# A change to a kernel

A Trainium2 kernel in raw Bass. Each change is traced through the code before it is run; then its result is given, and at the end why.

## The inputs

From the reference program:

~~~python
kernel_name = 'mk_flamingo_gated_d1_seqx_r2_0164e8'
~~~

The reference program's inputs, by name, type and shape:

~~~text
x: float32 [4, 2048, 512]
ctx_768: float32 [4, 77, 384]
g_xattn: float32 [1]
g_ffn: float32 [1]
L0_xattn_Wq: float32 [512, 1024]
L0_xattn_Wk: float32 [384, 1024]
L0_xattn_Wv: float32 [384, 1024]
L0_xattn_Wo: float32 [1024, 512]
L0_xattn_bo: float32 [512]
L0_ffn_W: float32 [8, 512, 512]
L0_ffn_b: float32 [8, 512]
L0_ffn_logits: float32 [8]
L0_ffn_u: float32 [8]
~~~

## The kernel

This version passes the check below. Parts that the changes do not touch are left out, as marked.

~~~python
from contextlib import ExitStack
import concourse.bass as bass
from concourse import mybir
ALU = mybir.AluOpType
ACT = mybir.ActivationFunctionType
AX = mybir.AxisListType
F32 = mybir.dt.float32
F16 = mybir.dt.float16
U32 = mybir.dt.uint32
P = 128
HEADS = 16
DH = 64
# ... lines 13 to 18 left out
def flamingo_layer(nc, x, ctx_in, g_xattn, g_ffn, wq, wk, wv, wo, bo, ffn_w, ffn_b, logits, u, out):
    B, SQ, D = x.shape
# ... lines 21 to 24 left out
    KT = D // P
# ... lines 26 to 28 left out
    NQ = SQ // P
# ... lines 30 to 42 left out
    HB = 512 // J
    BANKS = [(h, min(h + HB, HEADS)) for h in range(0, HEADS, HB)]
    NT = B * NQ
    RING = 2 * B
    FIRST = 6
    LOOPS = (NT - 2 - FIRST) // RING
    HD = D // 2
    PAIRS = NT // 2 - 2
    PRODUCTS = 7
    assert B == 4 and D == 512 and len(BANKS) == 3 and (NT - 2 - FIRST) % RING == 0
    with ExitStack() as stack:
# ... lines 54 to 64 left out
        fold_area = sb("fold_area", [P, KT * A_WORDS])
        a_split = [fold_area[:, k * A_WORDS:(k + 1) * A_WORDS].bitcast(F16).rearrange("p (s b n) -> p s b n", s=2, b=B) for k in range(KT)]
        c = Carve(fold_area)
        wo_raw = c.take(HP * D).rearrange("p (h n) -> p h n", h=HP)
# ... lines 69 to 78 left out
        wq_raw = c.take(KT * ID).rearrange("p (k n) -> p k n", k=KT)
        assert c.at <= 4 * A_WORDS
        MAIN_WORDS = B * 2 * MAIN * D // 2
        vw_area = sb("vw_area", [P, MAIN_WORDS + KT * B * SIDE // 2])
        vw = vw_area[:, 0:MAIN_WORDS].bitcast(F16).rearrange("p (b s c n) -> p b s c n", b=B, s=2, c=MAIN)
        vw_side = vw_area[:, MAIN_WORDS:].bitcast(F16).rearrange("p (t b c n) -> p t b c n", t=KT, b=B, c=4)
        assert KT * B * SIDE // 2 <= MAIN_WORDS // B
        sides = vw_area[:, (B - 1) * MAIN_WORDS // B:MAIN_WORDS].bitcast(F16).rearrange("p (t b n) -> p t b n", t=KT, b=B)
        work = sb("work", [P, 16592])
        def at(start, words):
            return work[:, start:start + words]
        xr = at(0, RING * D).rearrange("p (r n) -> p r n", r=RING)
        vT = at(D, HP * BJ).rearrange("p (h n) -> p h n", h=HP)
        c = Carve(work)
        c.at = RING * D
        xT = c.take(D)
        bo_split = xT.bitcast(F16).rearrange("p (s n) -> p s n", s=2)
        xT = xT.bitcast(F16).rearrange("p (s k n) -> p s k n", s=2, k=KT)
        room_b = c.take(D)
        xs = c.take(D).bitcast(F16).rearrange("p (s n) -> p s n", s=2)
        folds = c.at
        probs = c.take(HJ)
        xn_late = at(folds - HD, D)
        ps = c.take(KEYS // 2).bitcast(F16)
        pT = c.take(KEYS // 2).bitcast(F16).rearrange("p (c n) -> p c n", n=P)
        wf_split = c.take(PRODUCTS * D).bitcast(F16).rearrange("p (m s k n) -> p m s k n", m=PRODUCTS, s=2, k=2)
        x2T_at = c.at
        x2T = c.take(PRODUCTS * HD).bitcast(F16)
        x2s = c.take(D).bitcast(F16)
        room_a = c.take(D)
        room_c = c.take(HD)
# ... lines 110 to 116 stand in the diff
        wf_sum = [room.rearrange("p (k n) -> p k n", k=2) for room in (xr[:, RING - 2, :], xr[:, RING - 1, :], room_b)]
        c = Carve(work)
        c.at = folds
        kT = c.take(HP * BJ).rearrange("p (h n) -> p h n", h=HP)
        wqT = c.take(HP * D).rearrange("p (h n) -> p h n", h=HP)
        k_stage = [c.take(2 * BJ).rearrange("p (e n) -> p e n", e=2),
                   at(D + HP * BJ, 2 * BJ).rearrange("p (e n) -> p e n", e=2)]
        assert c.at <= x2T_at and D + HP * BJ + 2 * BJ <= RING * D
        free = x2T_at + KT * D
        v_stage = [at(start, 2 * D).rearrange("p (e n) -> p e n", e=2) for start in (x2T_at, free)]
        side_stage = [at(start, B * HEADS * REST).rearrange("p (b n) -> p b n", b=B) for start in (x2T_at + 2 * D, free)]
        assert free + 2 * D <= 16592 - D and 2 * D + B * HEADS * REST <= KT * D
        pick_area = sb("pick_area", [P, 88])
        pick, pick_idx = pick_area[0:1, 0:80], pick_area[0:1, 80:88].bitcast(U32)
        cst = sb("cst", [P, 32])
        stats = sb("stats", [P, 64])
        red = sb("red", [P, 64])
        VV, WO, KK, WQ, WF = range(5)
        FROM = [0, 6, 11, 16, 19]
        PARTS = [5, 4, 4, 2, 1]
        amax, top, pow2, rcp = red[:, 24:29], red[:, 29:34], red[:, 34:39], red[:, 39:44]
        scale_v, scale_q, scale_f, back_o = red[:, 44:45], red[:, 45:46], red[:, 46:47], red[:, 47:48]
# ... lines 139 to 155 left out
        wf_loaded, small_loaded, gates_loaded, bias_loaded = (
            sem("wf_loaded"), sem("small_loaded"), sem("gates_loaded"), sem("bias_loaded"))
# ... lines 158 to 170 left out
        wf_hi, wf_lo = sem("wf_hi"), sem("wf_lo")
# ... lines 172 to 176 left out
        k_staged, k_stage_hi, k_stage_lo = sem("k_staged"), sem("k_stage_hi"), sem("k_stage_lo")
# ... lines 178 to 182 left out
        x_loaded = [sem(f"x_loaded{r}") for r in range(RING)]
        turn_due = sem("turn_due")
        out_stored = [sem(f"out_stored{r}") for r in range(RING)]
        x_stats, x_var, ve1_ready, x_rstd, xn_ready = (
            sem("x_stats"), sem("x_var"), sem("ve1_ready"), sem("x_rstd"), sem("xn_ready"))
        x_hi, x_lo, xT_turned = sem("x_hi"), sem("x_lo"), sem("xT_turned")
        s_done, mx_ready, nmx_ready, exp_done = sem("s_done"), sem("mx_ready"), sem("nmx_ready"), sem("exp_done")
        rsum_ready, p_ready, p_hi, p_lo, pT_turned, pad_zeroed = (
            sem("rsum_ready"), sem("p_ready"), sem("p_hi"), sem("p_lo"), sem("pT_turned"), sem("pad_zeroed"))
# ... lines 192 to 197 left out
        def tile(o, m, lag):
            return o + (m + lag) // RING, (m + lag) % RING
        def valid(o):
            return not isinstance(o, int) or 0 <= o < NT // RING
        def nth(o, m, per=1):
            return o * (RING * per) + m * per
        def nth_pair(o, m, per=1):
            return o * (RING // 2 * per) + m // 2 * per
        def number(o, m):
            return o * RING + m if isinstance(o, int) else None
        def is_tile(o, m, *n):
            return number(o, m) in n
        def positive(o, m, back):
            return not isinstance(o, int) or o * RING + m - back >= 0
        def paired(o, m):
            return not isinstance(o, int) or 0 <= o * RING + m < 2 * PAIRS
        def alone(o, m):
            return isinstance(o, int) and 2 * PAIRS <= o * RING + m < NT
        def rows_of(o, m):
            return m % B, bass.ds((o * 2 + m // B) * P, P)
        GROUPS = 4
        def group_place(g):
            start = 2 * g * 2 * HD
            count = 1 if g == 3 else 2
            return x2T[:, start:start + count * 2 * HD].rearrange("p (s j k n) -> p s j k n", s=2, j=count, k=2)
        def group_stage(g):
            return x2s[:, 0:2 * (HD if g == 3 else D)].rearrange("p (s n) -> p s n", s=2)
        def operand(i):
            g, j = ((0, 0), (0, 1), (2, 0), (1, 0), (3, 0), (1, 1), (2, 1))[i]
            return group_place(g)[:, :, j]
        LONE = {2 * PAIRS: (0, 6), 2 * PAIRS + 1: (1, 7), 2 * PAIRS + 2: (2, 5), 2 * PAIRS + 3: (0, 0)}
        def lone_place(n):
            return group_place(LONE[n][0])
        def lone_bank(n):
            return banks[:, LONE[n][1], :]
        def groups_before(n):
            return GROUPS * PAIRS + n - 2 * PAIRS
        AS_LOADED, AS_SUMMED = (0, 1, 6), (4, 3, 2, 5)
        def xn_place(o, m):
            return room_b if is_tile(o, m, 0, 1) else xn_late
        def xT_place(o, m):
            return xT_second if is_tile(o, m, 1) else xT
# ... lines 240 to 246 stand in the diff
            return pT_last if is_tile(o, m, NT - 1) else pT
        def s_bank(m, k):
            h0, h1 = BANKS[k]
            return banks[:, (3 * m + k) % S_BANKS, 0:(h1 - h0) * J]
        def steps(eng, step):
            for n in range(FIRST):
                step(0, n)
            with eng.Fori(0, LOOPS) as o:
                for n in range(RING):
                    step(*tile(o, FIRST, n))
            for n in range(FIRST + LOOPS * RING, NT + 2):
                step(*tile(0, 0, n))
        UNITS = KT * HP
        VALUES = B * FOURS
        ROUND = [0, 4, 6, 2]
        STAGED_VALUES = [3, 6, 9, 12, 14]
        STAGED_KEYS = [3, 7, 11, 15, 19, 23, 25]
        V_PIECES = [(0, 2), (2, 4), (4, 8)]
        V_GROUPS = [(0, 2), (2, 4), (4, 6), (6, 7), (7, 8)]
        PROJECT, REMAINDER, VALUE, SPREAD, TURN, KEY, PASS = range(7)
        VISITS = [(PROJECT, 0), (PROJECT, 1), (PROJECT, 2), (REMAINDER, 0), (VALUE, 0), (PROJECT, 3), (REMAINDER, 1), (VALUE, 1),
                  (SPREAD, 0), (TURN, 0), (REMAINDER, 2), (VALUE, 2), (REMAINDER, 3), (KEY, 0), (KEY, 1), (VALUE, 3), (TURN, 1),
# ... lines 269 to 283 left out
        def key_unit(v):
            return (1 + v % 2, v // 2) if v < 2 * HP else ((v // HP + 1) % KT, v % HP)
# ... lines 286 to 289 left out
        def key_staged(v):
            return v in STAGED_KEYS
# ... lines 292 to 307 left out
        def probs_of(h0, h1):
            first = (h0 * J - BANKS[2][0] * J) % HJ
# ... lines 310 to 319 left out
        def _(sp):
# ... lines 321 to 327 left out
            sp.dma_start(room_b, bo.rearrange("(a n) -> a n", a=1).to_broadcast([P, D])).then_inc(bo_loaded, 16)
            for n in range(4):
                rows = slice(n * HP // 4, (n + 1) * HP // 4)
                sp.dma_start(wo_raw[:, rows, :], wo.rearrange("(h p) n -> p h n", p=P)[:, rows, :]).then_inc(wo_loaded[n], 16)
            for n in range(2):
                cols = slice(n * ID // 2, (n + 1) * ID // 2)
                sp.dma_start(wk_raw[:, :, cols], wk.rearrange("(k p) n -> p k n", p=P)[:, :, cols]).then_inc(wk_loaded[n], 16)
            sp.wait_ge(idx_ready, 1)
            op = sp.value_load(pick_idx[0:1, 0:1], min_val=0, max_val=NOPS - 1)
            sp.dma_start(wf_raw, ffn_w[bass.ds(op, 1), :, :].rearrange("o (k p) n -> p (o k) n", p=P)).then_inc(wf_loaded, 16)
            for n in range(2):
                rows = slice(n * KT // 2, (n + 1) * KT // 2)
                sp.dma_start(wq_raw[:, rows, :], wq.rearrange("(k p) n -> p k n", p=P)[:, rows, :]).then_inc(wq_loaded[n], 16)
            sp.dma_start(xr[:, 0, :], x[0, 0:P, :]).then_inc(x_loaded[0], 16)
            def due(semaphore, count):
                sp.wait_ge(semaphore, count)
                sp.sem_inc(turn_due, 1)
            def turn_x(o1, m1):
                due(x_lo, nth(o1, m1) + 1)
                if positive(o1, m1, 1) and not is_tile(o1, m1, 1):
                    due(s_done, nth(o1, m1, len(BANKS)))
                sp.dma_start_transpose(xT_place(o1, m1).rearrange("p s k n -> p (s k) n"),
                                       xs.rearrange("p s n -> p (s n)")).then_inc(xT_turned, 16)
# ... lines 351 to 358 stand in the diff
                sp.dma_start_transpose(group_place(g).rearrange("p s j k n -> p (s j k) n"),
                                       group_stage(g).rearrange("p s n -> p (s n)")).then_inc(x2T_turned, 16)
            sp.wait_ge(pads_set, 1)
            for t in range(KT):
                sp.wait_ge(side_lo, 4 * (t + 1))
                sp.dma_start_transpose(vw_side[:, t].rearrange("p b c n -> p (b c) n"),
                                       sides[:, t].rearrange("p b n -> p (b n)")).then_inc(side_turned, 16)
            sp.wait_ge(bo_ready, 3)
            sp.wait_ge(side_turned, 16 * KT)
            for b in range(B):
                for s in range(2):
                    sp.dma_start(vw_side[TAIL + TH:TAIL + TH + 1, :, b, 2 * s + 1, :],
                                 bo_split[0:1, s, :].rearrange("p (t n) -> p t n", t=KT)).then_inc(bo_set, 16)
            sp.wait_ge(v_folded, 4 * VALUES)
            sp.dma_start(xr[:, 1, :], x[1, 0:P, :]).then_inc(x_loaded[1], 16)
            sp.wait_ge(bo_set, 16 * 2 * B)
            turn_x(0, 0)
            sp.wait_ge(v_stage_lo, len(STAGED_VALUES))
            sp.wait_ge(side_lo, 4 * KT)
            sp.dma_start(wf_raw, ffn_w[bass.ds(op, 1), :, :].rearrange("o (k p) n -> p (o k) n", p=P)).then_inc(wf_again, 16)
            sp.wait_ge(k_stage_lo, key_staged_before(UNITS))
            turn_x(0, 1)
            def step(o, m):
                o1, m1 = tile(o, m, 1)
                if m % 2 == 0:
                    ended, ended_next = tile(o, m, -6), tile(o, m, -5)
                    if valid(ended[0]) and paired(*ended):
                        sp.wait_ge(f_added, nth_pair(*ended, PRODUCTS) + PRODUCTS)
                        for tile_done in (ended, ended_next):
                            batch, rows = rows_of(*tile_done)
                            sp.dma_start(out[batch, rows, :], xr[:, tile_done[1], :]).then_inc(out_stored[tile_done[1]], 16)
                    pair = tile(o, m, -4)
                    if valid(pair[0]) and paired(*pair):
# ... lines 392 to 395 left out
                    for lag in (2, 3):
                        ol, ml = tile(o, m, lag)
                        if valid(ol):
                            load_x(ol, ml)
                    if valid(o1) and not is_tile(o, m, 0):
                        turn_x(o1, m1)
                    if valid(pair[0]) and paired(*pair):
                        due(x2_lo, nth_pair(*pair, GROUPS) + 4)
                        turn_group(3)
                else:
                    pair = tile(o, m, -3)
                    if valid(pair[0]) and paired(*pair):
                        due(x2_lo, nth_pair(*pair, GROUPS) + 1)
                        if positive(*pair, 2):
                            due(f_done, nth_pair(*pair, PRODUCTS) - PRODUCTS + 2)
                        turn_group(0)
                    if is_tile(*pair, 2 * PAIRS):
                        turn_lone(2 * PAIRS)
                    if valid(o1):
                        turn_x(o1, m1)
                    if valid(pair[0]) and paired(*pair):
                        due(x2_lo, nth_pair(*pair, GROUPS) + 2)
                        if positive(*pair, 2):
                            due(f_done, nth_pair(*pair, PRODUCTS) - PRODUCTS + 6)
                        turn_group(1)
                    if is_tile(*pair, 2 * PAIRS):
                        turn_lone(2 * PAIRS + 1)
                if valid(o):
                    turned = probs_place(o, m)
# ... lines 425 to 434 stand in the diff
                            sp.dma_start_transpose(turned[:, s * NC:s * NC + EARLY, :],
                                                   ps[:, s * LOW:s * LOW + EARLY * P]).then_inc(pT_parts[s], 16)
                    due(p_tail, nth(o, m) + 1)
                    if early:
                        sp.dma_start_transpose(turned[:, EARLY:NC, :], ps[:, EARLY * P:LOW]).then_inc(pT_parts[2], 16)
# ... lines 440 to 445 stand in the diff
                    turn_lone(NT - 1)
                    store_lone(2 * PAIRS)
                    store_lone(2 * PAIRS + 1)
                    store_lone(NT - 2)
                    store_lone(NT - 1)
            def turn_lone(n):
                place, stage = lone_place(n), group_stage(0)
                due(x2_hi, groups_before(n) + 1)
                due(f_done, PRODUCTS * (PAIRS - 1) + {0: 2, 1: 6, 2: PRODUCTS, 3: PRODUCTS + 1}[n - 2 * PAIRS])
                sp.dma_start_transpose(place[:, 0].rearrange("p j k n -> p (j k) n"), stage[:, 0, :]).then_inc(x2T_high, 16)
                due(x2_lo, groups_before(n) + 1)
                sp.dma_start_transpose(place[:, 1].rearrange("p j k n -> p (j k) n"), stage[:, 1, :]).then_inc(x2T_turned, 16)
            def store_lone(n):
                o, m = tile(0, 0, n)
                batch, rows = rows_of(o, m)
                sp.wait_ge(out_ready, n - 2 * PAIRS + 1)
                sp.dma_start(out[batch, rows, :], xr[:, m, :]).then_inc(out_stored[m], 16)
            steps(sp, step)
            for r in range(RING):
                sp.wait_ge(out_stored[r], 16 * (NT // RING))
        @block.gpsimd
        def _(pool):
# ... lines 468 to 471 left out
            pool.dma_start(gate_in[:, 0:1], g_xattn.rearrange("(a n) -> a n", a=1).to_broadcast([P, 1])).then_inc(gates_loaded, 16)
            pool.dma_start(gate_in[:, 1:2], g_ffn.rearrange("(a n) -> a n", a=1).to_broadcast([P, 1])).then_inc(gates_loaded, 16)
# ... lines 474 to 504 left out
            def key_split(v):
                k, h = key_unit(v)
                n = key_staged_before(v)
                value = pair_of_stage(k_stage[n % 2])
                pool.wait_ge(k_staged, n + 1)
                nc.gpsimd.tensor_copy(pair_of_heads(k, 0, h), value).then_inc(k_stage_hi, 1)
                pool.wait_ge(k_stage_hi, n + 1)
                nc.gpsimd.tensor_tensor(pair_of_heads(k, 1, h), value, pair_of_heads(k, 0, h), ALU.subtract).then_inc(k_stage_lo, 1)
            for kind, n in VISITS:
                if kind == REMAINDER:
                    side_split(n)
                if kind == VALUE and staged(n):
                    value_split(n)
                if kind == KEY and key_staged(n):
                    key_split(n)
                if (kind, n) == (REMAINDER, 1):
                    x_scale(0, 0)
                if (kind, n) == (KEY, 24):
                    x_scale(0, 1)
            pool.wait_ge(a_done, 2 * UNITS)
            both = ps.rearrange("p (s n) -> p s n", s=2)
            nc.gpsimd.memset(both[:, :, BODY + TAIL + TH:LOW], 0.0).then_inc(pad_zeroed, 1)
            pool.wait_ge(pad_zeroed, 1)
            nc.gpsimd.memset(both[:, :, BODY + TAIL + TH:BODY + TAIL + TH + 1], 2.0 ** PROB_BITS).then_inc(pad_zeroed, 1)
            def weights_summed():
# ... lines 530 to 540 stand in the diff
                nc.gpsimd.tensor_tensor(t4, b21, t2, ALU.subtract).then_inc(wf_summed, 1)
            def step(o, m):
                on, mn = tile(o, m, 2)
                o2, m2 = tile(o, m, -2)
                if valid(o2):
                    pool.wait_ge(x2_var, nth(o2, m2) + 1)
                    nc.gpsimd.tensor_tensor(ve2, mv2[:, 1:2], eps, ALU.add).then_inc(ve2_ready, 1)
                    pool.wait_ge(ve2_ready, nth(o2, m2) + 1)
                    nc.gpsimd.tensor_tensor(rstd2, ve2, neg_half, ALU.pow).then_inc(x2_rstd, 1)
                if valid(o2):
                    pool.wait_ge(x2n_ready, nth(o2, m2) + 1)
                if valid(o2) and m % 2 == 1 and paired(o2, m2):
                    pair = nth_pair(o2, m2, GROUPS)
                    left, right = slice(0, HD), slice(HD, D)
                    if positive(o2, m2, 2):
                        pool.wait_ge(x2_lo, pair)
                    nc.gpsimd.tensor_tensor(room_c, room_b[:, left], room_b[:, right], ALU.add).then_inc(x2_summed, 1)
                    pool.wait_ge(x2_summed, pair + 1)
                    nc.gpsimd.tensor_tensor(room_b[:, left], room_a[:, left], room_b[:, left], ALU.subtract).then_inc(x2_summed, 1)
                    pool.wait_ge(x2_summed, pair + 2)
                    pool.wait_ge(x2_lo, pair + 1)
                    nc.gpsimd.tensor_tensor(room_a[:, left], room_c, room_a[:, left], ALU.subtract).then_inc(x2_summed, 1)
                    pool.wait_ge(x2_summed, pair + 3)
                    nc.gpsimd.tensor_tensor(room_a[:, right], room_a[:, right], room_a[:, left], ALU.subtract).then_inc(x2_summed, 1)
                if valid(o2):
                    if is_tile(o2, m2, 0):
                        pool.wait_ge(bias_ready, 1)
# ... lines 568 to 577 stand in the diff
            for b in range(B):
                act.wait_ge(ctxT_done, b + 1)
                nc.scalar.copy(ctxT[:, :, b * J:(b + 1) * J],
                               banks[:, b, 0:CT * J].rearrange("p (k n) -> p k n", k=CT)).then_inc(ctxT_copied, 1)
            act.wait_ge(small_loaded, 32)
            act.wait_ge(pick_step, 2)
            nc.scalar.activation(pick[0:1, 24:32], pick[0:1, 16:24], ACT.Exp, accum_out=pick[0:1, 32:33]).then_inc(pick_step, 1)
            act.wait_ge(pick_step, 3)
            nc.scalar.activation(pick[0:1, 33:34], pick[0:1, 32:33], ACT.Ln).then_inc(pick_step, 1)
            nc.scalar.activation(pick[0:1, 40:48], pick[0:1, 8:16], ACT.Ln).then_inc(pick_step, 1)
            act.wait_ge(pick_step, 5)
            nc.scalar.activation(pick[0:1, 48:56], pick[0:1, 40:48], ACT.Ln, scale=-1.0).then_inc(pick_step, 1)
            act.wait_ge(gates_loaded, 32)
            nc.scalar.activation(gates, gate_in, ACT.Tanh).then_inc(gate_ready, 1)
            def x_normalized(o1, m1):
                act.wait_ge(x_rstd, nth(o1, m1, 2) + 2)
                if not is_tile(o1, m1, 0, 1):
                    act.wait_ge(xT_turned, nth(o1, m1, 16))
                    act.wait_ge(p_lo, nth(o1, m1, 4) - 4)
                nc.scalar.activation(xn_place(o1, m1), xr[:, m1, :], ACT.Identity, bias=nm1, scale=rstd1).then_inc(xn_ready, 1)
            def x_high(o1, m1):
                act.wait_ge(xn_ready, nth(o1, m1) + 1)
                if positive(o1, m1, 1):
                    act.wait_ge(xT_turned, nth(o1, m1, 16))
                nc.scalar.activation(xs[:, 0, :], xn_place(o1, m1), ACT.Copy, scale=2.0 ** XN_BITS).then_inc(x_hi, 1)
# ... lines 603 to 623 left out
            def value_high(n):
                first = pair_of(VALUE, n)
                act.wait_ge(v_folded, 4 * (n + 1))
                if n >= VALUES - FOURS:
                    act.wait_ge(side_turned, 16 * KT)
                if staged(n):
                    m = staged_before(n)
                    if m == 1:
                        act.wait_ge(side_lo, 4 * KT)
# ... lines 633 to 637 left out
            def key_high(v):
# ... lines 639 to 641 left out
                if key_staged(v):
                    n = key_staged_before(v)
                    if n >= 2:
                        act.wait_ge(k_stage_lo, n - 1)
# ... lines 646 to 660 left out
                if kind == KEY:
                    key_high(n)
                if kind == TURN and n % 2 == 1:
                    copy_q(n)
                if (kind, n) == (VALUE, 2):
                    x_normalized(0, 0)
                if (kind, n) == (REMAINDER, 3):
                    x_high(0, 0)
            act.wait_ge(exp_scale_ready, 2)
            def exponentials(o, m, k):
                h0, h1 = BANKS[k]
                act.wait_ge(nmx_ready, nth(o, m, len(BANKS)) + k + 1)
                o1, m1 = tile(o, m, 1)
                if k == 2 and valid(o1):
                    act.wait_ge(x_lo, nth(o1, m1) + 1)
                for h in range(h0, h1):
                    nc.scalar.activation(probs_of(h, h + 1), s_bank(m, k)[:, (h - h0) * J:(h - h0 + 1) * J], ACT.Exp,
                                         bias=nmx[:, h:h + 1], scale=exp_scale, accum_out=sums[:, h:h + 1]).then_inc(exp_done, 1)
            def probs_high(o, m, n):
                h0, h1 = heads_of(PIECES[n])
                act.wait_ge(p_ready, nth(o, m, 2) + n + 1)
                if not positive(o, m, 1):
# ... lines 683 to 691 stand in the diff
                nc.scalar.activation(by_rest(ps[:, MAIN * P + h0 * REST:MAIN * P + h1 * REST]), values[:, :, CORE:J], ACT.Copy,
                                     scale=2.0 ** PROB_BITS).then_inc(p_hi, 1)
            def group_high(g, value):
                nc.scalar.activation(group_stage(g)[:, 0, :], value, ACT.Copy, scale=2.0 ** XN_BITS).then_inc(x2_hi, 1)
            def group_high_of(o, m, g):
                if positive(o, m, 2) or g > 0:
                    act.wait_ge(x2T_turned, nth_pair(o, m, 16 * GROUPS) + 16 * g)
                if g == 0:
                    act.wait_ge(x2n_ready, nth(o, m) + 1)
                    if is_tile(o, m, 0):
                        act.wait_ge(wf_lo, PRODUCTS)
                    group_high(0, room_a)
                elif g == 1:
                    act.wait_ge(x2n_ready, nth(o, m) + 2)
                    act.wait_ge(x2_summed, nth_pair(o, m, GROUPS) + 2)
                    group_high(1, room_b)
                elif g == 2:
                    act.wait_ge(x2_summed, nth_pair(o, m, GROUPS) + 4)
                    group_high(2, room_a)
                else:
                    group_high(3, room_c)
            def lone_high(n):
                act.wait_ge(x2T_turned, 16 * groups_before(n))
                if n > 2 * PAIRS:
                    act.wait_ge(x2T_high, 16 * (n - 2 * PAIRS))
                act.wait_ge(x2n_ready, n + 1)
                group_high(0, room_b if n % 2 else room_a)
            def weights_high(places):
                (b11, b12), (b21, b22) = wf_quarter
                t1, t2, t4 = wf_sum
                act.wait_ge(scale_f_ready, 1)
                act.wait_ge(wf_again, 16)
                for i in places:
                    if i == 4:
                        act.wait_ge(wf_summed, 4)
                    part = (b11, b21, t2, b12, t1, t4, b22)[i]
                    nc.scalar.activation(wf_split[:, i, 0], part, ACT.Copy, scale=scale_f).then_inc(wf_hi, 1)
            def step(o, m):
                o1, m1 = tile(o, m, 1)
                pair = tile(o, m, -4 if m % 2 == 0 else -3)
                grouped = valid(pair[0]) and paired(*pair)
# ... lines 733 to 738 stand in the diff
                    lone_high(2 * PAIRS)
                if valid(o):
                    exponentials(o, m, 0)
                    exponentials(o, m, 1)
                if is_tile(o, m, 2):
                    act.wait_ge(bias_loaded, 16)
                    act.wait_ge(gate_ready, 1)
                    nc.scalar.activation(bias, bias, ACT.Copy, scale=gates[:, 1:2]).then_inc(bias_ready, 1)
                if grouped:
                    group_high_of(*pair, 3 if m % 2 == 0 else 1)
                if m % 2 == 1 and is_tile(*pair, 2 * PAIRS):
                    lone_high(2 * PAIRS + 1)
                if valid(o):
                    exponentials(o, m, 2)
                    probs_high(o, m, 0)
                    probs_high(o, m, 1)
# ... lines 755 to 762 stand in the diff
                    lone_high(number(o, m) - 2)
            steps(act, step)
        @block.vector
        def _(dve):
            draw_logits, shifted_logits = pick[0:1, 0:8], pick[0:1, 16:24]
            dve.wait_ge(small_loaded, 32)
            nc.vector.reduce_max(pick[0:1, 34:35], draw_logits, AX.X).then_inc(pick_step, 1)
            dve.wait_ge(pick_step, 1)
            nc.vector.tensor_scalar(shifted_logits, draw_logits, pick[0:1, 34:35], None, ALU.subtract).then_inc(pick_step, 1)
            dve.wait_ge(pick_step, 6)
            nc.vector.tensor_scalar(pick[0:1, 56:64], shifted_logits, pick[0:1, 33:34], None, ALU.subtract).then_inc(pick_step, 1)
            dve.wait_ge(pick_step, 7)
            nc.vector.tensor_tensor(pick[0:1, 64:72], pick[0:1, 56:64], pick[0:1, 48:56], ALU.subtract).then_inc(pick_step, 1)
            dve.wait_ge(pick_step, 8)
            nc.vector.max(pick[0:1, 72:80], pick[0:1, 64:72]).then_inc(pick_step, 1)
            dve.wait_ge(pick_step, 9)
            nc.vector.max_index(pick_idx[0:1, :], pick[0:1, 72:80], pick[0:1, 64:72]).then_inc(idx_ready, 1)
            def part(m, n, data):
                return nc.vector.tensor_reduce(part_of(m, n), data, AX.XY, ALU.max, apply_absolute_value=True).then_inc(parts_ready[m], 1)
            def largest(m):
                dve.wait_ge(parts_ready[m], PARTS[m])
                nc.vector.reduce_max(amax[:, m:m + 1], parts_of(m), AX.X).then_inc(amax_ready[m], 1)
# ... lines 785 to 792 left out
            def x_moments(o1, m1):
                dve.wait_ge(x_loaded[m1], o1 * 16 + 16)
                nc.vector.bn_stats(bn1, xr[:, m1, :]).then_inc(x_stats, 1)
            def x_variance():
                nc.vector.bn_aggr(mv1, bn1).then_inc(x_var, 1)
            def x_low(o1, m1):
                dve.wait_ge(x_hi, nth(o1, m1) + 1)
                low(xs[:, 1, :], xn_place(o1, m1), 2.0 ** XN_BITS, xs[:, 0, :]).then_inc(x_lo, 1)
# ... lines 801 to 880 left out
            for kind, n in VISITS:
# ... lines 882 to 889 left out
                if (kind, n) == (PROJECT, 2):
                    for half in range(2):
                        dve.wait_ge(wq_loaded[half], 16)
                        part(WQ, half, wq_raw[:, half * KT // 2:(half + 1) * KT // 2, :])
# ... lines 894 to 909 left out
                if (kind, n) == (KEY, 1):
                    x_low(0, 0)
# ... lines 912 to 918 left out
            NB = len(BANKS)
            def maxima(o, m, k):
                h0, h1 = BANKS[k]
                dve.wait_ge(s_done, nth(o, m, NB) + k + 1)
                nc.vector.reduce_max(mx[:, h0:h1], by_head(s_bank(m, k)), AX.X).then_inc(mx_ready, 1)
                dve.wait_ge(mx_ready, nth(o, m, NB) + k + 1)
                nc.vector.tensor_scalar(nmx[:, h0:h1], mx[:, h0:h1], nexp_scale, None, ALU.mult).then_inc(nmx_ready, 1)
            def softmax(o, m, n):
# ... lines 927 to 931 left out
                nc.vector.tensor_tensor(values, values, factors.unsqueeze(2).to_broadcast([P, h1 - h0, J]), ALU.mult).then_inc(p_ready, 1)
            def probs_low(o, m, n):
# ... lines 934 to 938 left out
                low(by_core(lo[:, cols]), values[:, :, 0:CORE], 2.0 ** PROB_BITS, by_core(hi[:, cols])).then_inc(p_lo, 1)
                cols = slice(MAIN * P + h0 * REST, MAIN * P + h1 * REST)
                low(by_rest(lo[:, cols]), values[:, :, CORE:J], 2.0 ** PROB_BITS, by_rest(hi[:, cols])).then_inc(p_lo, 1)
            def attention_sum(o, m):
# ... lines 943 to 945 left out
                nc.vector.scalar_tensor_tensor(out=xr[:, m, :], in0=o_ps, scalar=o_scale, in1=xr[:, m, :],
                                               op0=ALU.mult, op1=ALU.add).then_inc(x2_ready, 1)
                dve.wait_ge(x2_ready, nth(o, m) + 1)
                nc.vector.bn_stats(bn2, xr[:, m, :]).then_inc(x2_stats, 1)
            def x2_variance(o, m):
                nc.vector.bn_aggr(mv2, bn2).then_inc(x2_var, 1)
            def x2_normalized(o, m):
# ... lines 953 to 955 left out
                elif is_tile(o, m, NT - 2, NT - 1):
                    dve.wait_ge(x2_lo, groups_before(number(o, m) - 2) + 1)
                elif positive(o, m, 2):
                    dve.wait_ge(x2_lo, nth_pair(o, m, GROUPS) - (1 if m % 2 == 0 else 2))
                nc.vector.tensor_scalar(room_b if m % 2 else room_a, xr[:, m, :], mv2[:, 0:1], rstd2, ALU.subtract, ALU.mult).then_inc(x2n_ready, 1)
# ... lines 961 to 968 left out
            def added(o, m, i):
# ... lines 970 to 972 left out
                cols = (slice(0, HD), slice(0, HD), slice(0, HD), slice(HD, D), slice(HD, D), slice(0, HD), slice(HD, D))[i]
                half = xr[:, m + tile_half, cols]
# ... lines 975 to 984 left out
            def lone_output(n):
# ... lines 986 to 988 left out
                nc.vector.scalar_tensor_tensor(out=xr[:, m, :], in0=lone_bank(n), scalar=f_scale, in1=xr[:, m, :],
# ... lines 990 to 998 left out
            def step(o, m):
                even = m % 2 == 0
                o1, m1 = tile(o, m, 1)
# ... lines 1002 to 1004 left out
                ended = tile(o, m, -6)
                pair = tile(o, m, -4 if even else -3)
                begun = tile(o, m, -4 if even else -5)
                grouped = valid(pair[0]) and paired(*pair)
                multiplied = valid(begun[0]) and paired(*begun)
                if even and valid(ended[0]) and paired(*ended):
                    added(*ended, 6)
                if not even and multiplied:
                    added(*begun, 2)
                    added(*begun, 3)
                if valid(o2):
                    dve.wait_ge(x2_stats, nth(o2, m2) + 1)
                if is_tile(o, m, 0):
                    x_low(o1, m1)
                if valid(o):
                    maxima(o, m, 0)
                if grouped:
                    group_low_of(*pair, 2 if even else 0)
                if not even and is_tile(*pair, 2 * PAIRS):
                    lone_low(2 * PAIRS)
                if valid(o2):
                    x2_variance(o2, m2)
                if valid(o):
# ... lines 1028 to 1036 stand in the diff
                if is_tile(o, m, 2):
                    weights_low(AS_SUMMED, len(AS_LOADED))
                if multiplied:
                    added(*begun, 0 if even else 4)
                    added(*begun, 1 if even else 5)
                if valid(o):
                    softmax(o, m, 0)
                if grouped:
                    group_low_of(*pair, 3 if even else 1)
                if not even and is_tile(*pair, 2 * PAIRS):
                    lone_low(2 * PAIRS + 1)
                if valid(on):
                    x_moments(on, mn)
                if valid(on):
                    dve.wait_ge(x_stats, nth(on, mn) + 1)
                if valid(o):
                    softmax(o, m, 1)
                if valid(on):
                    x_variance()
                if valid(o):
                    probs_low(o, m, 0)
                    probs_low(o, m, 1)
                if is_tile(o, m, NT, NT + 1):
                    lone_low(number(o, m) - 2)
                if valid(op):
                    attention_sum(op, mp)
                if is_tile(o, m, NT + 1):
                    lone_output(2 * PAIRS)
                    lone_output(2 * PAIRS + 1)
                    lone_output(NT - 2)
                    lone_output(NT - 1)
            steps(dve, step)
        @block.tensor
        def _(pe):
# ... lines 1071 to 1074 left out
            def spread(m, bank, at=0):
                pe.wait_ge(amax_ready[m], 1)
                nc.tensor.transpose(banks[:, bank, at:at + P], amax[:, m:m + 1].to_broadcast([P, P]), ident).then_inc(amax_spread[m], 1)
# ... lines 1078 to 1104 left out
            def query_turned(n):
# ... lines 1106 to 1108 left out
                for h in (2 * n, 2 * n + 1):
                    for k in range(KT):
# ... lines 1111 to 1113 left out
            def taken_before(place):
# ... lines 1115 to 1125 left out
                elif kind == REMAINDER:
                    pe.wait_ge(side_staged, 2 * (n + 1))
                elif kind == VALUE and staged(n):
                    pe.wait_ge(v_staged, staged_before(n) + 1)
                elif kind == VALUE:
                    pe.wait_ge(vw_lo, highs_after(n))
                elif kind == SPREAD:
                    for m in (KK, WQ, WF):
                        pe.wait_ge(pow_step[m], 1)
                elif kind == TURN:
                    pe.wait_ge(wqT_copied[n % 2], n // 2 + 1)
                elif key_staged(n):
# ... lines 1138 to 1193 left out
            def bank_folded(n):
                taken = max(v for v in range(UNITS) if pair_of(KEY, v) == n // 2 * 2)
                pe.wait_ge(a_lo, key_highs_after(max(taken, UNITS - HP - 1)))
                pe.wait_ge(k_stage_lo, key_staged_before(UNITS - HP))
                pe.wait_ge(k_staged, key_staged_before(taken + 1))
            def heads_folded(n):
                needed = UNITS - HP + (3, 5, 7)[n]
                pe.wait_ge(a_lo, key_highs_after(needed))
                pe.wait_ge(k_stage_lo, key_staged_before(needed + 1))
            def all_folded():
                pe.wait_ge(a_lo, key_highs_after(UNITS - 1))
                pe.wait_ge(k_stage_lo, key_staged_before(UNITS))
            def scores(o, m):
                pe.wait_ge(xT_turned, nth(o, m, 16) + 16)
                turned = xT_place(o, m)
                for n, (h0, h1) in enumerate(BANKS):
                    if is_tile(o, m, 0):
                        bank_folded(n)
                    elif is_tile(o, m, 1) and n == 0:
                        all_folded()
                    elif n == 0:
                        pe.wait_ge(exp_done, nth(o, m, HEADS) - HEADS)
                    else:
                        pe.wait_ge(exp_done, nth(o, m, HEADS) - HEADS + BANKS[n - 1][1])
                    for k in LAST_FOLDED:
                        if is_tile(o, m, 0) and k == LAST_FOLDED[-1]:
                            heads_folded(n)
                        mm = split_products(s_bank(m, n), lambda s: turned[:, s, k, :],
                                            lambda s: a_split[k][:, s, m % B, h0 * J:h1 * J], k == LAST_FOLDED[0], k == LAST_FOLDED[-1])
# ... lines 1223 to 1229 stand in the diff
                    pe.wait_ge(pT_turned, nth(o, m, 16) + 16)
                if positive(o, m, 1):
                    pe.wait_ge(x2_ready, nth(o, m))
                else:
                    all_folded()
                    pe.wait_ge(vw_lo, highs_after(VALUES - 1))
                    pe.wait_ge(v_stage_lo, len(STAGED_VALUES))
                    pe.wait_ge(side_turned, 16 * KT)
                    pe.wait_ge(bo_set, 16 * 2 * B)
                def values_of(s, ch):
                    return vw[:, b, s, ch, :] if ch < MAIN else vw_side[:, :, b, 2 * s, :]
                if early:
                    for ch in range(EARLY):
                        for s in range(2):
                            nc.tensor.matmul(o_ps, turned[:, ch, :], values_of(s, ch), start=(ch, s) == (0, 0), stop=False)
                    pe.wait_ge(pT_parts[1], turns)
                    for ch in range(EARLY):
                        nc.tensor.matmul(o_ps, turned[:, NC + ch, :], values_of(0, ch), start=False, stop=False)
                    pe.wait_ge(pT_parts[2], turns)
                    for ch in range(EARLY, NC - 1):
                        for s in range(2):
                            nc.tensor.matmul(o_ps, turned[:, ch, :], values_of(s, ch), start=False, stop=False)
# ... lines 1252 to 1282 left out
            def lone(n):
# ... lines 1284 to 1286 left out
                if n == NT - 2:
                    pe.wait_ge(f_added, PRODUCTS * PAIRS)
                if n == NT - 1:
                    pe.wait_ge(exp_done, HEADS * (NT - 1))
# ... lines 1291 to 1302 left out
            def step(o, m):
# ... lines 1304 to 1306 left out
                multiplied = valid(begun[0]) and paired(*begun)
                if valid(o):
# ... lines 1309 to 1312 left out
                if valid(op):
                    attention(op, mp)
                if is_tile(o, m, NT):
# ... lines 1316 to 1321 left out
                if is_tile(o, m, NT):
                    lone(2 * PAIRS + 1)
                    lone(NT - 2)
                if is_tile(o, m, NT + 1):
                    lone(NT - 1)
# ... lines 1327 to 1345 left out
~~~

## The check

Each version is built for the chip and then run in the instruction-level simulator with its race detector on. The run must end, and the outputs must be finite and agree with the reference within bounds. A version can fail by a data race, a semaphore race, a deadlock, NaN or inf, wrong values, a read of memory that it has not written, or a refusal by the build. The simulator fills memory that was never written with NaN and refuses most reads of bytes that still belong to an earlier tile.

## Change 1, to the kernel above

~~~diff
--- before.py
+++ after.py
@@ -110,7 +110,7 @@
         bias = c.take(D)
         assert c.at == 16592
         ident = bias[:, 0:P]
-        xT_second = xr[:, RING - 1, :].bitcast(F16).rearrange("p (s k n) -> p s k n", s=2, k=KT)
+        xT_second = xr[:, RING // 2, :].bitcast(F16).rearrange("p (s k n) -> p s k n", s=2, k=KT)
         pT_last = fold_area[:, 0:KEYS // 2].bitcast(F16).rearrange("p (c n) -> p c n", n=P)
         wf_raw = at(x2T_at, KT * D).rearrange("p (k n) -> p k n", k=KT)
         wf_quarter = [[wf_raw[:, 2 * r:2 * r + 2, n * HD:(n + 1) * HD] for n in range(2)] for r in range(2)]
@@ -240,7 +240,7 @@
         PIECES = [(0, 2), (2, 3)]
         EARLY = BANKS[1][1] * CORE // P
         def turned_early(o, m):
-            return is_tile(o, m, 0, NT - 1)
+            return is_tile(o, m, 0, 1, NT - 1)
         def heads_of(piece):
             return BANKS[piece[0]][0], BANKS[piece[1] - 1][1]
         def probs_place(o, m):
@@ -351,8 +351,6 @@
             def load_x(ol, ml):
                 if positive(ol, ml, RING):
                     sp.wait_ge(out_stored[ml], nth(ol, 0, 16) // RING if isinstance(ol, int) else ol * 16)
-                if is_tile(ol, ml, RING - 1):
-                    sp.wait_ge(xT_turned, 32)
                 batch, rows = rows_of(ol, ml)
                 sp.dma_start(xr[:, ml, :], x[batch, rows, :]).then_inc(x_loaded[ml], 16)
             def turn_group(g):
@@ -425,10 +423,8 @@
                     early = turned_early(o, m)
                     if not positive(o, m, 1):
                         sp.wait_ge(pad_zeroed, 2)
-                    elif not early:
+                    elif not early or is_tile(o, m, 1):
                         due(o_done, nth(o, m))
-                    if is_tile(o, m, 1):
-                        sp.dma_start(bias, ffn_b[bass.ds(op, 1), :].to_broadcast([P, D])).then_inc(bias_loaded, 16)
                     if early:
                         for s, half_ready in enumerate((p_hi, p_lo)):
                             due(half_ready, nth(o, m, 4) + 2)
@@ -440,6 +436,8 @@
                     due(p_lo, nth(o, m, 4) + 4)
                     start = NC + EARLY if early else 0
                     sp.dma_start_transpose(turned[:, start:, :], ps[:, start * P:]).then_inc(pT_turned, 16)
+                    if is_tile(o, m, 1):
+                        sp.dma_start(bias, ffn_b[bass.ds(op, 1), :].to_broadcast([P, D])).then_inc(bias_loaded, 16)
                 if is_tile(o, m, NT):
                     turn_lone(NT - 2)
                 if is_tile(o, m, NT + 1):
@@ -530,11 +528,10 @@
                 (b11, b12), (b21, b22) = wf_quarter
                 t1, t2, t4 = wf_sum
                 pool.wait_ge(wf_again, 16)
-                pool.wait_ge(p_lo, 4)
+                pool.wait_ge(nmx_ready, 1)
                 nc.gpsimd.tensor_tensor(t1, b12, b11, ALU.subtract).then_inc(wf_summed, 1)
                 pool.wait_ge(wf_summed, 1)
                 nc.gpsimd.tensor_tensor(b12, b22, b12, ALU.subtract).then_inc(wf_summed, 1)
-                pool.wait_ge(s_done, 2 * len(BANKS))
                 nc.gpsimd.tensor_tensor(t2, b22, t1, ALU.subtract).then_inc(wf_summed, 1)
                 pool.wait_ge(wf_summed, 3)
                 pool.wait_ge(x_lo, 2)
@@ -568,10 +565,10 @@
                     if is_tile(o2, m2, NT - 2, NT - 1):
                         pool.wait_ge(x2_lo, groups_before(number(o2, m2)) + 1)
                     nc.gpsimd.tensor_tensor(xr[:, m2, :], xr[:, m2, :], bias, ALU.add).then_inc(x2b_ready, 1)
+                if is_tile(o, m, 0):
+                    weights_summed()
                 if valid(on):
                     x_scale(on, mn)
-                if is_tile(o, m, 0):
-                    weights_summed()
             steps(pool, step)
         @block.scalar
         def _(act):
@@ -683,9 +680,9 @@
                     act.wait_ge(pad_zeroed, 2)
                 elif n == 0:
                     act.wait_ge(pT_turned, nth(o, m, 16))
-                    if is_tile(o, m, 1):
+                    if is_tile(o, m, 1, 2):
                         for part_turned in pT_parts:
-                            act.wait_ge(part_turned, 16)
+                            act.wait_ge(part_turned, 16 * number(o, m))
                 values = by_head(probs_of(h0, h1))
                 nc.scalar.activation(by_core(ps[:, h0 * CORE:h1 * CORE]), values[:, :, 0:CORE], ACT.Copy,
                                      scale=2.0 ** PROB_BITS).then_inc(p_hi, 1)
@@ -733,6 +730,8 @@
                 if valid(o1):
                     x_normalized(o1, m1)
                     x_high(o1, m1)
+                if is_tile(o, m, 0):
+                    weights_high(AS_LOADED)
                 if grouped:
                     group_high_of(*pair, 2 if m % 2 == 0 else 0)
                 if m % 2 == 1 and is_tile(*pair, 2 * PAIRS):
@@ -755,8 +754,6 @@
                     act.wait_ge(p_hi, nth(o, m, 4) + 4)
                     nc.scalar.copy(ps.rearrange("p (s n) -> p s n", s=2)[:, :, HJ:HJ + TH],
                                    ps[:, BODY:HJ].rearrange("p (s n) -> p s n", s=2)).then_inc(p_tail, 1)
-                if is_tile(o, m, 0):
-                    weights_high(AS_LOADED)
                 if is_tile(o, m, 1):
                     weights_high(AS_SUMMED)
                 if is_tile(o, m, NT, NT + 1):
@@ -1028,9 +1025,11 @@
                     maxima(o, m, 1)
                 if valid(o2):
                     x2_normalized(o2, m2)
+                if is_tile(o, m, 1):
+                    x_low(o1, m1)
                 if valid(o):
                     maxima(o, m, 2)
-                if valid(o1) and not is_tile(o, m, 0):
+                if valid(o1) and not is_tile(o, m, 0, 1):
                     x_low(o1, m1)
                 if is_tile(o, m, 1):
                     weights_low(AS_LOADED, 0)
@@ -1223,7 +1222,7 @@
                     mm.then_inc(s_done, 1)
             def attention(o, m):
                 b, turned, early = m % B, probs_place(o, m), turned_early(o, m)
-                turns = 16 if is_tile(o, m, 0) else 32
+                turns = 16 if is_tile(o, m, 0) else 32 if is_tile(o, m, 1) else 48
                 if early:
                     pe.wait_ge(pT_parts[0], turns)
                 else:
~~~

### Trace

1. Hunks in order.
- `xT_second`: `xr[:, 7, :]` becomes `xr[:, 4, :]`.
- `turned_early`: tile 1 added.
- `load_x`: the `xT_turned` 32 wait for tile 7 goes.
- SP step: `o_done` is still awaited for tile 1; the `bias` DMA moves behind the last `pT_turned` transpose of tile 1.
- Pool `weights_summed`: `p_lo` 4 becomes `nmx_ready` 1; `s_done` 6 goes.
- Pool step: `weights_summed` now precedes `x_scale(on, mn)`.
- ACT `probs_high`: tiles 1 and 2 wait on `pT_parts`, 16 and 32.
- ACT step 0: `weights_high(AS_LOADED)` moves from the end to just after `x_high`.
- DVE step 1: `x_low` moves ahead of `maxima(o, m, 2)`.
- PE: `turns` is 16, 32, 48.

2. Layout of `work`. `folds` = 4096 + 3*512 = 5632. The `work` takes end at 16592, so 16J + KEYS = 3792. With three banks and KEYS a multiple of 256, J = 77 and KEYS = 2560, with HP = 8 and BJ = 308. Then `wf_split` = [9424, 13008) and `x2T_at` = 13008. The second carve gives `kT` [5632, 8096), `wqT` [8096, 12192), `k_stage[0]` [12192, 12808). In the ring, `vT` = [512, 2976) and `k_stage[1]` = [2976, 3592).

3. `xT_second` at words 2048..2560 lies inside `vT`. Is `vT` still being read when `turn_x(0, 1)` writes? SP passes `sp.wait_ge(v_folded, 4 * VALUES)` earlier in its own program, so those folds are complete. The end of its life is the load of tile 4, at SP step 2 (lag 2). SP step 1 runs `turn_x(0, 2)`, whose `due(s_done, nth(o1, m1, len(BANKS)))` is 6, so tile 1's scores have finished reading. Closed.

4. The `load_x` wait removed. Tile 7 is loaded at step 4 into `xr[7]`, which is now only t2. SP step 3 does `due(x2_lo, 1)`, which needs `group_high_of` for tile 0, and that waits `wf_lo` for all PRODUCTS. The readers of t1 and t2 have ended, so tiles 6 and 7 load safely.

5. Pool sums. t1 = `xr[6]` [3072, 3584) and t2 = `xr[7]` [3584, 4096) both overlap `k_stage[1]`. Is `nmx_ready` 1 late enough? It needs `s_done` 1, and before that PE runs `heads_folded(0)`: needed = 24 + 3 = 27, so `k_stage_lo` must cover all seven STAGED_KEYS. It is. t2 no longer lies on `xT_second`, so dropping `s_done` 6 exposes nothing. t4 goes to `room_b`, still guarded by `pool.wait_ge(x_lo, 2)`.

6. Early turning of tile 1. SP waits `o_done` 1, so tile 0's attention has left `pT`. Parts 0 and 1 follow `p_hi` and `p_lo` at 4+2, part 2 follows `p_tail` 2. The semaphores stand at 16, 32, 48 for tiles 0, 1, NT-1, matching `turns`. ACT overwriting `ps` for tile 2 waits `16 * number(o, m)` = 32 on each part and `pT_turned` 32. Balanced.

7. Bias DMA. It still follows SP's `o_done` wait in step 1; its reader, ACT at tile 2, waits `bias_loaded` 16. Nothing in ACT step 1 waits for it, so moving it later forms no cycle.

8. DVE `x_low(0, 2)` in step 1 waits `x_hi` 3, whose ACT instruction waits `xT_turned` 32 and `p_lo` 4. None of these needs `maxima(0, 1, 2)`. SP's `turn_x(0, 1)` was issued before its steps. No circular wait shows. Pool's new order is also free: `weights_summed` waits for `nmx_ready` 1 and `x_lo` 2, both reached in DVE step 0, where no printed line needs tile 2's `x_scale`.

9. ACT `weights_high(AS_LOADED)` writes `wf_split[:, i, 0]` for i = 0, 1, 6: words [9424, 9680), [9936, 10192), [12496, 12752). The first two lie in `wqT`, the third in `k_stage[0]`. Before the change the writes followed `exponentials(0, 0, 2)`, hence `nmx_ready` 3 and `s_done` 3, hence `k_stage_lo` 7. That link is gone from in front of them.

10. `wqT` first. PE reads it for the folds. ACT runs `key_high` on every KEY visit, evacuating the results; its wait on the fold is among the left-out lines, so that part is not judged.

11. `k_stage[0]`. STAGED_KEYS[6] = 25 and 6 % 2 = 0, so unit 25 is staged there. Pool's `key_split(25)` reads it twice: in the `tensor_copy` with `k_stage_hi` 7, and in the `tensor_tensor` with `k_stage_lo` 7. What does ACT wait on before overwriting it?
- `key_high(25)` waits `k_stage_lo` at n-1 = 5 only, before it writes the slot.
- `x_normalized(0, 1)` waits `x_rstd` 4, from `x_scale(0, 1)`, issued by Pool at `(KEY, 24)`, ahead of `key_split(25)`.
- `x_high(0, 1)` waits `xn_ready` 2 and `xT_turned` 16; `turn_x(0, 0)` is issued before SP's `k_stage_lo` wait.
- `weights_high` waits `scale_f_ready` 1 and `wf_again` 16. SP issues that DMA after `v_stage_lo` and `side_lo`, but before `sp.wait_ge(k_stage_lo, key_staged_before(UNITS))`.

None reaches `k_stage_lo` 7.

12. Could another chain help? PE's printed waits for all of `k_stage_lo` sit in `scores` and `attention`, which ACT no longer awaits here. `pad_zeroed` is awaited only in `probs_high`, afterwards. `v_stage_lo` would order it only if the last staged VALUE visit (14) came after KEY 25 on Pool; the VISITS tail is left out. But `x_scale(0, 1)` at `(KEY, 24)` uses tile 1, loaded after every `v_folded`, which suggests the values end earlier. The Trainium skill's overview says engines are parallel and an unsynchronised concurrent access to one memory is a real hazard, so ACT's and Pool's program orders do not order each other.

13. Weighing. Waits and counts for `xT_second`, the sums and the early turn close. The earlier ACT weight split does not: ACT's write of `wf_split[:, 6, 0]` over words 12496..12752 is unordered with Pool's last read of `k_stage[0]`. A race report there is the forecast. What could overturn it is a link in the left-out visit order or in `key_high`.

Verdict before the run: it fails with a data race (chance of passing: 27 in 100).

### Result

The version failed with a data race.

~~~text
RaceCondition: Single-core race (core 0)
WRITE(work) without proper synchronization with prior op READ(work) which is Pool instruction #66, but this WRITE is only synchronized with Pool instructions through #64.
Prior Instruction I-832 :  PL TensorTensor wait:S[k_stage_hi]>=7 out=[dt.float16@fold_area_set+5005:[[39424, 128], [154, 2], [1232, 4], [1, 77]]] in=[dt.float32@work_set+12192:[[16592, 128], [1, 616]], dt.float16@fold_area_set+77:[[39424, 128], [154, 2], [1232, 4], [1, 77]]] op=AluOpType.subtract  update:S[k_stage_lo]++1
Current Instruction I-1370 : ACT Activation out=[dt.float16@work_set+24992:[[33184, 128], [1, 512]]] in=[dt.float32@work_set+14288:[[16592, 128], [512, 2], [1, 256]], 0, dt.float32@red_set+46:[[64, 128], [1, 1]], 0] func=ActivationFunctionType.Copy  update:S[wf_hi]++1
~~~

## Trying a fix

Step 11 found this fault. Pool #66 is its subtraction of `key_split(25)`, with `k_stage_hi` 7, reading from word 12192. ACT's I-1370 writes at fp16 24992, word 12496, in `wf_split[:, 6, 0]`. ACT needs `k_stage_lo` 7 first.

~~~diff
--- before.py
+++ after.py
@@ -732,4 +732,5 @@
                     x_high(o1, m1)
                 if is_tile(o, m, 0):
+                    act.wait_ge(k_stage_lo, key_staged_before(UNITS))
                     weights_high(AS_LOADED)
                 if grouped:
~~~

All seven staged units must now have been split before ACT writes the weights, and DVE's low halves follow through `wf_hi`. Pool issues `key_split(25)` before its steps, and its printed waits there need nothing from ACT's step 0, so no cycle shows. The count is the one SP already awaits. The remaining risk is a second fault in the early turn of tile 1 or in the reordered sums, whose printed waits and counts appear to close. Chance of passing: 80 in 100.

The patched version passed the check.

The run confirms that the added wait closes the reported race and that no deadlock follows; the patched version was not run on a chip. The patch cures the fault: ACT now waits for the subtract that ends Pool's use of the area. It gives up the overlap of the early weight split with Pool's last staged splits. The other hunks passed together and are not proven one by one. That DVE's low halves follow through `wf_hi` rests on the body of `weights_low`, which is left out. In the printed lines DVE runs `weights_low(AS_LOADED, 0)` in step 1, after `maxima(0, 0, 0)`, whose `s_done` 1 comes after `heads_folded(0)` and so after `k_stage_lo` 7.

## Why change 1 failed

The deciding rule, that engines are ordered only by semaphores, is from the Trainium skill's big-picture page, which calls unsynchronised access a real hazard. Before the change, the exponentials ahead of the weight split supplied the order through `nmx_ready`, `s_done` and PE's `heads_folded`. On a chip the result can be wrong: words overwritten before the subtract would spoil the low half that `key_split(25)` writes, and words overwritten before its `tensor_copy` the high half too. How often that happens was not measured.

The trace in hindsight. The forecast was right, and step 11 decided it. The word ranges of steps 2 and 9 agree with the message.

Step 12 is false in "`pad_zeroed` is awaited only in `probs_high`": SP has `sp.wait_ge(pad_zeroed, 2)` and Pool `pool.wait_ge(pad_zeroed, 1)`. In ACT's printed lines it does stand only there, so the finding holds. Step 4's "which is now only t2" leaves out that the first eight words of `xr[7]`, 3584 to 3591, also lie in `k_stage[1]`, as the ranges of steps 2 and 5 show. Pool reads that stage before it writes t2, so the load of tile 7 still closes.

Step 12's view of the left-out VISITS tail was a guess. The message settles that doubt, since ACT is ordered only through Pool #64. Step 10 left the `wqT` overlap open on left-out lines; the patched version's pass shows no race there in the simulator.

To carry over. When a write into a reused SBUF area is moved ahead of work whose waits implied that the old contents were read, list every old tile under its words and find, for each access to it, a wait or an explicit drain, direct or through a chain of other engines' waits, that cannot pass before that access has completed.
